# A change to a kernel

A Trainium2 kernel in raw Bass. Each change is traced through the code before it is run; then its result is given, and at the end why.

## The inputs

The reference program's inputs, by name, type and shape:

~~~text
L0_attn_x: float32 [8, 512, 128]
L0_attn_qkv_w: float32 [384, 128]
L0_attn_qkv_b: float32 [384]
L0_attn_proj_w: float32 [128, 128]
L0_attn_proj_b: float32 [128]
L0_ffn_Wqkv: float32 [6, 128, 3072]
L0_ffn_q_scale: float32 [6, 64]
L0_ffn_k_scale: float32 [6, 64]
L0_ffn_Wo: float32 [6, 1024, 128]
L0_ffn_ln_g: float32 [6, 128]
L0_ffn_ln_b: float32 [6, 128]
L0_ffn_W1: float32 [6, 128, 682]
L0_ffn_b1: float32 [6, 682]
L0_ffn_W2: float32 [6, 341, 128]
L0_ffn_b2: float32 [6, 128]
~~~

## The kernel

This version passes the check below. Parts that the changes do not touch are left out, as marked.

~~~python
import numpy as np
import concourse.bass as bass
from concourse import mybir
from contextlib import ExitStack
F32 = mybir.dt.float32
BF16 = mybir.dt.bfloat16
ALU = mybir.AluOpType
ACT = mybir.ActivationFunctionType
AX = mybir.AxisListType
D = 128
B = 8
S = 512
T = S // 128
HEADS = 16
LAYERS = 6
HD = D // HEADS
A_SCALE = 1.0 / float(np.sqrt(HD))
ROWS = 64
WD = 64
INNER = HEADS * WD
WIN = 32
HALF = 8
STEPS = 2 * T
QK_SCALE = 8.0
MASKED = -1.0e30
FF = 341
FC = [128, 128, FF - 256]
EPS = 1e-5
NVEC = 9
def flat(ap):
    return ap.rearrange("p a b -> p (a b)")
def program(nc, xT, a_wT, a_b, a_pT, a_pb, a_rope, win_rope, masks, ident_in,
            wqkv, wo, w1, w2, vecs, qk_scale, outT):
    ctx = ExitStack()
    with ctx:
        def sem(name):
            return ctx.enter_context(nc.semaphore(name))
        def sb(stack, name, shape, dt=F32):
            return stack.enter_context(nc.sbuf_tensor(name, shape, dt))
        def ps(stack, name, shape, dt=F32):
            return stack.enter_context(nc.psum_tensor(name, shape, dt))
# ... lines 42 to 44 left out
        ident = sb(ctx, "ident", [128, 128])
        ident_bf = sb(ctx, "ident_bf", [128, 128], BF16)
        mean_w = sb(ctx, "mean_w", [128, 128])
        eps_col = sb(ctx, "eps_col", [128, 1])
        mask_bf = sb(ctx, "mask_bf", [128, 128 + 2 * 256], BF16)
# ... lines 50 to 68 left out
        def alone(engine):
            engine.sem_inc(waited, 1)
# ... lines 71 to 100 left out
        def ln_finish(dve, dst, b0, v, gain=None, bias=None):
# ... lines 102 to 120 left out
        def ln_vector(dve, dst, b0, v, bank, gain=None, bias=None):
# ... lines 122 to 125 left out
        part = ExitStack()
# ... lines 127 to 136 left out
        rest = sb(part, "rest", [128, T, 2 * D])
        qk_st = sb(part, "qk_st", [128, 2, T * HEADS, ROWS], BF16)
        qkT = sb(part, "qkT", [128, 2, 2, HEADS // 2, S], BF16)
        v_a = sb(part, "v_a", [128, 2, T, HEADS, HD + 1])
        mx_a = sb(part, "mx_a", [128, 2, T, 8])
        mx_rest = sb(part, "mx_rest", [128, T, 8])
        mx_st = sb(part, "mx_st", [128, T, 2 * 3 * 4], BF16)
        mx_T = sb(part, "mx_T", [24, S], BF16)
        pT_a = sb(part, "pT_a", [128, 4, S])
        rs_a = sb(part, "rs_a", [128, T, 8])
        ao_t = sb(part, "ao_t", [128, T, D])
        ao_a = sb(part, "ao_a", [128, S])
        s1_psum = ps(part, "s1_psum", [128, 2, S])
        s2_psum = ps(part, "s2_psum", [128, 2, S])
        o_psum = ps(part, "o_psum", [128, 2, S])
        tr_psum = ps(part, "tr_psum", [128, 2, S], BF16)
        m_psum = ps(part, "m_psum", [128, S])
# ... lines 154 to 156 left out
        a_qkv = sem("a_qkv")
        a_v = sem("a_v")
# ... lines 159 to 162 left out
        rest_ready = sem("rest_ready")
        part2_ready = sem("part2_ready")
        parts_ready = sem("parts_ready")
        fill_done = sem("fill_done")
        fill_read = sem("fill_read")
        s1_done = sem("s1_done")
        max_done = sem("max_done")
        mx_step = sem("mx_step")
        mt_done = sem("mt_done")
        mt_read = sem("mt_read")
        mt_in = sem("mt_in")
        s2_done = sem("s2_done")
        p_ready = sem("p_ready")
        pv_a = sem("pv_a")
        rs_ready = sem("rs_ready")
        ao_ready = sem("ao_ready")
        aot_done = sem("aot_done")
        aot_read = sem("aot_read")
        a_out = sem("a_out")
        a_done = sem("a_done")
        UNITS1 = [(0, [0, 1, 2, 3])] + [(1, [0, 1]), (1, [2, 3])] + [(j, [e]) for j in (2, 3) for e in range(4)]
        UNITS2 = [(k, [e]) for k in (0, 1) for e in range(4)] + [(2, [0, 1]), (2, [2, 3])] + [(3, [0, 1, 2, 3])]
        NQ = len(UNITS1)
        NU = 4 * NQ
        def unit(units, p):
            quad = p // NQ
            return (quad // 2, quad % 2) + units[p % NQ]
        Q_PARTS = (slice(0, 3), slice(4, 6), slice(3, 4))
        K_PARTS = (slice(2, 5), slice(1, 6, 4), slice(0, 1))
        MROW = 6 * HD
# ... lines 193 to 198 left out
        def places(ap):
            return ap.rearrange("p (j h) r d -> p j h r d", h=HEADS)
        def since(engine, semaphore, value):
            if not (isinstance(value, int) and value < 1):
                engine.wait_ge(semaphore, value)
        def fills_before(t):
            return 0 if isinstance(t, int) and t < -1 else 8 * t + 12
        def maxima_before(t):
            return 2 * t + 2
        def slots(engine, slot):
            slot(-2, 0, True, False, False)
            slot(-1, 1, True, True, False)
            with engine.Fori(0, B // 2 - 1) as pair:
                slot(pair * 2, 0, True, True, True)
                slot(pair * 2 + 1, 1, True, True, True)
            slot(B - 2, 0, False, True, True)
            slot(B - 1, 1, False, False, True)
        FILL_AT = (1, 3, 5, 7)
        PROJ_AT = (2, 4, 6, 8)
        MAXIMA_AT = NU // 2 + 7
        PART1_AT = 20
        with nc.Block() as block:
            @block.sync
            def _(sp):
                sp.dma_start(x1[:, :, :], xT).then_inc(x_in, 16)
                sp.dma_start(ident[:, :], ident_in).then_inc(const_in, 16)
                sp.dma_start(mask_f[:, :], masks).then_inc(const_in, 16)
                sp.dma_start(w_qkv_a[:, :], a_wT).then_inc(const_in, 16)
                sp.dma_start(bias_a[:, :], a_b.partition_broadcast(128)).then_inc(const_in, 16)
                sp.dma_start(w_proj_a[:, :], a_pT).then_inc(const_in, 16)
                sp.dma_start(bias_proj[:, :], a_pb).then_inc(const_in, 16)
                sp.dma_start(rope_a[:, :, :, :], a_rope).then_inc(const_in, 16)
                def slot(t, parity, prep, one, two):
                    if one:
                        for g in range(2):
                            sp.wait_ge(mt_read, maxima_before(t) + g + 1)
                            for par in range(2):
                                r = 64 * par + MROW
                                sp.dma_start(qkT[r:r + 3, 1 - parity, 0, 4 * g:4 * g + 4, :],
                                             mx_T[12 * par:12 * par + 12, :]).then_inc(mt_in, 16)
                slots(sp, slot)
            @block.gpsimd
            def _(pool):
                pool.memset(mean_w[:, :], 1.0 / D).then_inc(const_ready, 1)
                pool.memset(eps_col[:, :], EPS).then_inc(const_ready, 1)
                pool.memset(v_a[:, :, :, :, :], 1.0).then_inc(const_ready, 1)
                pool.memset(qk_st[:, 0, :, :], 0.0).then_inc(const_ready, 1)
                pool.memset(qk_st[:, 1, :, :], -1.0).then_inc(const_ready, 1)
                pool.wait_ge(const_in, 7 * 16)
                pool.tensor_copy(ident_bf[:, :], ident[:, :]).then_inc(const_ready, 1)
                pool.tensor_copy(mask_bf[:, :], mask_f[:, :]).then_inc(const_ready, 1)
                pool.wait_ge(const_ready, 7)
                def slot(t, parity, prep, one, two):
                    if one:
                        pool.wait_ge(ao_ready, 2 * t + 2)
                        alone(pool)
                        pool.tensor_copy(v_a[:, 1 - parity, :, :, 0:HD],
                                         qkv_a[:, :, 2 * D:3 * D].rearrange("p j (h d) -> p j h d", d=HD)).then_inc(a_v, 1)
                    if prep:
                        s = t + 2
                        half = HD // 2
                        qk = qkv_a[:, :, 0:2 * D].rearrange("p j (h d) -> p j h d", d=HD)
                        ra = rot_a[:, :, :].rearrange("p j (h d) -> p j h d", d=HD)
                        rb = rot_b[:, :, :].rearrange("p j (h d) -> p j h d", d=HD)
                        def table(i, lo, hi):
                            return rope_a[:, :, i, lo:hi].unsqueeze(2).broadcast_to([128, T, 2 * HEADS, hi - lo])
                        pool.wait_ge(a_qkv, 4 * s + 4)
                        since(pool, parts_ready, 2 * s)
                        alone(pool)
                        pool.tensor_tensor(ra, qk, table(0, 0, HD), ALU.mult).then_inc(a_rota, 1)
                        pool.tensor_tensor(rb[:, :, :, 0:half], qk[:, :, :, half:HD], table(1, half, HD), ALU.mult).then_inc(a_rotb, 1)
                        pool.tensor_tensor(rb[:, :, :, half:HD], qk[:, :, :, 0:half], table(1, 0, half), ALU.mult).then_inc(a_rotb, 1)
                        pool.wait_ge(a_rota, s + 1)
                        pool.wait_ge(a_rotb, 2 * s + 2)
                        alone(pool)
                        pool.tensor_tensor(rot_a[:, :, :], rot_a[:, :, :], rot_b[:, :, :], ALU.add).then_inc(a_rope_done, 1)
                        pool.wait_ge(part1_ready, 2 * s + 2)
                        pool.wait_ge(a_rope_done, s + 1)
                        alone(pool)
                        for i in range(2):
                            pool.tensor_tensor(by_head(rest, i), by_head(rot_a, i),
                                               places(st_part(i, 0))[:, :, :, 0, :], ALU.subtract).then_inc(rest_ready, 1)
                        pool.wait_ge(rest_ready, 2 * s + 2)
                        alone(pool)
                        for i in range(2):
                            pool.tensor_copy(places(st_part(i, 1))[:, :, :, 0, :], by_head(rest, i)).then_inc(part2_ready, 1)
                            pool.tensor_copy(places(st_part(i, 1))[:, :, :, 1, :], by_head(rest, i)).then_inc(part2_ready, 1)
                        pool.wait_ge(part2_ready, 4 * s + 4)
                        alone(pool)
                        for i in range(2):
                            pool.tensor_tensor(places(st_part(i, 2))[:, :, :, 0, :], by_head(rest, i),
                                               places(st_part(i, 1))[:, :, :, 0, :], ALU.subtract).then_inc(parts_ready, 1)
                slots(pool, slot)
            @block.scalar
            def _(act):
# ... lines 294 to 298 left out
                act.wait_ge(ln_done, B)
                def slot(t, parity, prep, one, two):
                    fills = fills_before(t)
                    def read_fill(n, buf, g):
                        act.wait_ge(fill_done, fills + n + 1)
                        pr = 4 * g + 2 * (n % 2)
                        act.activation(qkT[:, buf, (n // 2) % 2, pr:pr + 2, :], tr_psum[:, :, :], ACT.Copy).then_inc(fill_read, 1)
                    def read_maxima(g):
                        n = maxima_before(t) + g
                        act.wait_ge(mt_done, n + 1)
                        since(act, mt_in, 32 * n)
                        act.activation(mx_T[:, :], tr_psum[0:24, 0, :], ACT.Copy).then_inc(mt_read, 1)
                    if prep:
                        since(act, a_proj, 4 * (t + 2))
                        alone(act)
                        act.activation(xa[:, :], xn[:, t + 2, :], ACT.Copy).then_inc(a_x, 1)
                    for p in range(NU):
                        if two:
                            _, _, k, es = unit(UNITS2, p)
                            w = len(es) * 128 * (T - k)
                            act.wait_ge(s2_done, t * NU + p + 1)
                            act.wait_ge(pv_a, t * NU + p + 1)
                            alone(act)
                            act.activation(pT_a[:, p % 4, 0:w], s2_psum[:, p % 2, 0:w], ACT.Exp, scale=A_SCALE).then_inc(p_ready, 1)
                        if one and p - 1 in FILL_AT:
                            read_fill(FILL_AT.index(p - 1), 1 - parity, 1)
                        if one and p == MAXIMA_AT + 1:
                            read_maxima(0)
                        if prep and p == PART1_AT:
                            act.wait_ge(a_rope_done, t + 3)
                            alone(act)
                            for i in range(2):
                                for r in range(3):
                                    ins = act.activation(places(st_part(i, 0))[:, :, :, r, :], by_head(rot_a, i), ACT.Copy)
                                ins.then_inc(part1_ready, 1)
                    if prep:
                        for n in range(3):
                            read_fill(4 * one + n, parity, 0)
                    if one:
                        read_maxima(1)
                    if two:
                        act.wait_ge(aot_done, t + 1)
                        act.activation(ao_a[:, :], m_psum[:, :], ACT.Copy).then_inc(aot_read, 1)
                    if prep:
                        read_fill(4 * one + 3, parity, 0)
                slots(act, slot)
                act.wait_ge(a_done, B + 1)
                with act.Fori(0, B // 2) as pair:
                    b0 = pair * 2
                    ln_scalar(act, x1, b0, b0 + B, ln_bank)
            @block.tensor
            def _(pe):
# ... lines 351 to 354 left out
                    ln_tensor(pe, b0, ln_bank)
                pe.wait_ge(ln_done, B)
                def slot(t, parity, prep, one, two):
                    fills, maxima = fills_before(t), maxima_before(t)
                    def rows(par):
                        return slice(ROWS * par, ROWS * par + ROWS)
                    def row_scores(p):
                        g, par, j, es = unit(UNITS1, p)
                        w = 128 * (j + 1)
                        if p in (0, 2 * NQ):
                            since(pe, fill_read, fills if p == 0 else fills + 4)
                        since(pe, max_done, (t + 1) * NU + p - 1)
                        alone(pe)
                        for i, e in enumerate(es):
                            nc.tensor.matmul(s1_psum[:, p % 2, w * i:w * i + w],
                                             qkT[rows(par), 1 - parity, 0, 4 * g + e, 128 * j:128 * j + 128],
                                             qkT[rows(par), 1 - parity, 1, 4 * g + e, 0:w], start=i == 0, stop=False)
                        for i, e in enumerate(es):
                            ins = nc.tensor.matmul(s1_psum[:, p % 2, w * i + w - 128:w * i + w], ident_bf[:, :],
                                                   mask_bf[:, 0:128], start=False, stop=e == es[-1])
                        ins.then_inc(s1_done, 1)
                    def column_scores(p):
                        g, par, k, es = unit(UNITS2, p)
                        w = 128 * (T - k)
                        if p in (0, 2 * NQ):
                            pe.wait_ge(mt_in, 32 * (2 * t + g + 1))
                        pe.wait_ge(p_ready, t * NU + p + 1)
                        alone(pe)
                        for i, e in enumerate(es):
                            nc.tensor.matmul(s2_psum[:, p % 2, w * i:w * i + w],
                                             qkT[rows(par), parity, 1, 4 * g + e, 128 * k:128 * k + 128],
                                             qkT[rows(par), parity, 0, 4 * g + e, 128 * k:S], start=i == 0, stop=False)
                        for i, e in enumerate(es):
                            ins = nc.tensor.matmul(s2_psum[:, p % 2, w * i:w * i + 128], mask_bf[:, 0:128],
                                                   ident_bf[:, :], start=False, stop=e == es[-1])
                        ins.then_inc(s2_done, 1)
                    def values(p):
                        g, par, k, es = unit(UNITS2, p)
                        w = 128 * (T - k)
                        if p == 0:
                            pe.wait_ge(a_v, t + 1)
                        if p in (0, 2 * NQ):
                            pe.wait_ge(ao_ready, 2 * t + g + 1)
                        pe.wait_ge(p_ready, t * NU + p + 3)
                        alone(pe)
                        for i, e in enumerate(es):
                            h = 2 * e + par
                            first, last = p % (2 * NQ) == 0, p % (2 * NQ) == 2 * NQ - 1 and e == es[-1]
                            for j in range(k, T):
                                at = w * i + 128 * (j - k)
                                c = (j * 8 + h) * (HD + 1)
                                ins = nc.tensor.matmul(o_psum[:, g, c:c + HD + 1], pT_a[:, p % 4, at:at + 128],
                                                       v_a[:, parity, k, 8 * g + h, :],
                                                       start=first and j == k, stop=last and j == T - 1)
                        ins.then_inc(pv_a, 1)
                    def bank_free(n_fills, n_maxima):
                        since(pe, fill_read, fills + n_fills)
                        since(pe, mt_read, maxima + n_maxima)
                    def fill(n, g, before, n_maxima):
                        bank_free(before + n, n_maxima)
                        alone(pe)
                        pr = 4 * g + 2 * (n % 2)
                        for c in range(2):
                            for j in range(T):
                                at = HEADS * j + 2 * (pr + c)
                                ins = nc.tensor.transpose(tr_psum[:, c, 128 * j:128 * j + 128],
                                                          qk_st[:, n // 2, at:at + 2, :], ident_bf[:, :])
                        ins.then_inc(fill_done, 1)
                    def transpose_maxima(g, before):
                        bank_free(before, g)
                        pe.wait_ge(mx_step, 5 * (maxima + g + 1))
                        alone(pe)
                        for j in range(T):
                            ins = nc.tensor.transpose(tr_psum[0:24, 0, 128 * j:128 * j + 128], mx_st[:, j, :], ident_bf[:, :])
                        ins.then_inc(mt_done, 1)
                    def project(j):
                        if j == 0:
                            pe.wait_ge(a_x, t + 3)
                            since(pe, a_done, t + 1)
                        else:
                            pe.wait_ge(a_qkv, 4 * (t + 2) + j)
                        alone(pe)
                        nc.tensor.matmul(m_psum[:, 0:3 * D], xa[:, 128 * j:128 * j + 128], w_qkv_a[:, :],
                                         start=True, stop=True).then_inc(a_proj, 1)
                    early = 4 * one
                    for p in range(NU):
                        if one:
                            row_scores(p)
                        if two:
                            column_scores(p)
                            if p >= 2:
                                values(p - 2)
                        if one and p in FILL_AT:
                            fill(FILL_AT.index(p), 1, 0, 0)
                        if prep and p in PROJ_AT:
                            project(PROJ_AT.index(p))
                        if one and p == MAXIMA_AT:
                            transpose_maxima(0, 4)
                    if prep:
                        pe.wait_ge(parts_ready, 2 * (t + 3))
                        fill(0, 0, early, one)
                    if two:
                        values(NU - 2)
                    if prep:
                        fill(1, 0, early, one)
                    if two:
                        values(NU - 1)
                    if prep:
                        fill(2, 0, early, one)
                    if one:
                        transpose_maxima(1, early + 3 * prep)
                    if two:
                        pe.wait_ge(ao_ready, 2 * t + 4)
                        if prep:
                            pe.wait_ge(a_qkv, 4 * (t + 3))
                        else:
                            pe.wait_ge(a_done, t + 1)
                        alone(pe)
                        for j in range(T):
                            ins = nc.tensor.transpose(m_psum[:, 128 * j:128 * j + 128], ao_t[:, j, :], ident[:, :])
                        ins.then_inc(aot_done, 1)
                    if prep:
                        fill(3, 0, early, 2 * one)
                    if two:
                        pe.wait_ge(aot_read, t + 1)
                        alone(pe)
                        nc.tensor.matmul(m_psum[:, :], w_proj_a[:, :], ao_a[:, :], start=True, stop=True).then_inc(a_out, 1)
                slots(pe, slot)
                pe.wait_ge(a_done, B + 1)
                with pe.Fori(0, B // 2) as pair:
                    b0 = pair * 2
                    ln_tensor(pe, b0 + B, ln_bank)
            @block.vector
            def _(dve):
# ... lines 489 to 492 left out
                    b0 = pair * 2
                    ln_vector(dve, xn, b0, b0, ln_bank)
                dve.sem_inc(a_done, 1)
                dve.sem_inc(ao_ready, 2)
                dve.sem_inc(p_ready, 2)
                dve.sem_inc(pv_a, 4)
                def slot(t, parity, prep, one, two):
                    def maximum(p):
                        g, par, j, es = unit(UNITS1, p)
                        n, w = len(es), 128 * (j + 1)
                        dve.wait_ge(s1_done, (t + 1) * NU + p + 1)
                        alone(dve)
                        at = 4 * par + es[0]
                        dve.tensor_reduce(mx_a[:, g, j, at:at + n], s1_psum[:, p % 2, 0:n * w].rearrange("p (e w) -> p e w", w=w),
                                          AX.X, ALU.max).then_inc(max_done, 1)
                    def split_maxima(g, step):
                        n = maxima_before(t) + g
                        m = mx_a[:, g, :, :].rearrange("p j (a e) -> p j a e", e=4)
                        rest4 = mx_rest[:, :, :].rearrange("p j (a e) -> p j a e", e=4)
                        parts = mx_st[:, :, :].rearrange("p j (a c e) -> p j a c e", a=2, c=3)
                        if step == 0:
                            since(dve, mt_done, n)
                            dve.wait_ge(max_done, (t + 1) * NU + 2 * NQ * (g + 1))
                        else:
                            dve.wait_ge(mx_step, 5 * n + step)
                        alone(dve)
                        if step % 2 == 0:
                            src = m if step == 0 else rest4
                            ins = dve.tensor_copy(parts[:, :, :, step // 2, :], src)
                        else:
                            src = m if step == 1 else rest4
                            ins = dve.tensor_tensor(rest4, src, parts[:, :, :, step // 2, :], ALU.subtract)
                        ins.then_inc(mx_step, 1)
                    def normalise(g):
                        dve.wait_ge(pv_a, t * NU + 2 * NQ * (g + 1) + 4)
                        dve.wait_ge(ao_ready, 2 * t + g + 2)
                        alone(dve)
                        o = o_psum[:, g, 0:T * 8 * (HD + 1)].rearrange("p (j h d) -> p j h d", j=T, h=8)
                        dve.reciprocal(rs_a[:, :, :], o[:, :, :, HD]).then_inc(rs_ready, 1)
                        dve.wait_ge(rs_ready, 2 * t + g + 1)
                        alone(dve)
                        dve.tensor_tensor(ao_t[:, :, 64 * g:64 * g + 64].rearrange("p j (h d) -> p j h d", d=HD),
                                          o[:, :, :, 0:HD], rs_a[:, :, :].unsqueeze(3).broadcast_to([128, T, 8, HD]),
                                          ALU.mult).then_inc(ao_ready, 1)
                    since(dve, mx_step, 5 * maxima_before(t))
                    for p in range(NU):
                        if two and p == 2 * NQ + 2:
                            normalise(0)
                        if one:
                            maximum(p)
                            if 0 <= p - 2 * NQ < 5:
                                split_maxima(0, p - 2 * NQ)
                        if prep and p - 1 in PROJ_AT:
# ... lines 546 to 549 left out
                            alone(dve)
                            dve.tensor_tensor(qkv_a[:, j, :], m_psum[:, 0:3 * D], bias_a[:, :], ALU.add).then_inc(a_qkv, 1)
                    if one:
                        for step in range(5):
                            split_maxima(1, step)
                    if two:
                        normalise(1)
                        dve.wait_ge(a_out, t + 1)
                        alone(dve)
                        dve.scalar_tensor_tensor(x1[:, t, :], m_psum[:, :], bias_proj[:, :], x1[:, t, :],
                                                 ALU.add, ALU.add).then_inc(a_done, 1)
                slots(dve, slot)
                with dve.Fori(0, B // 2) as pair:
# ... lines 563 to 565 left out
        part = ExitStack()
# ... lines 567 to 588 left out
        pr = sb(part, "pr", [128, 2, HALF, WD])
# ... lines 590 to 641 left out
        ATT_IN = 3 * 16
        FFN_IN = 3 * 16
        HW = HALF * WD
# ... lines 645 to 647 left out
        HEAD, BODY, TAIL = range(3)
        LAG = 3
# ... lines 650 to 814 left out
                def scores(base, i):
                    j, g = i // 2, i % 2
                    pe.wait_ge(t_read, 2 * (base + i) + 2)
                    first = 128 + (0 if j == 0 else 256)
                    for par in range(2):
                        nc.tensor.matmul(s_psum[:, par, 0:256], ident_bf[:, :], mask_bf[:, first:first + 256],
                                         start=True, stop=False)
                    for par in range(2):
                        r = slice(64 * par, 64 * par + 64)
                        for c in range(4):
                            for w in range(4):
                                ins = nc.tensor.matmul(s_psum[32 * w:32 * w + 32, par, 64 * c:64 * c + 64],
                                                       qT[r, i % 2, c, 32 * w:32 * w + 32],
                                                       kT[r, 4 * g + c, 128 * j + 32 * w:128 * j + 32 * w + 64],
                                                       start=False, stop=c == 3)
                    ins.then_inc(s_done, 1)
# ... lines 831 to 836 left out
                def values(base, i, par):
                    n = base + i
                    pe.wait_ge(pt_read, n + 1)
                    pe.wait_ge(proj_read, 4 * n + 6)
                    alone(pe)
                    r = slice(64 * par, 64 * par + 64)
                    for c in range(4):
                        for w in range(4):
                            ins = nc.tensor.matmul(ov_psum[32 * w:32 * w + 32, par, 64 * c:64 * c + 64],
                                                   pT[r, i % 2, 128 * c + 32 * w:128 * c + 32 * w + 32],
                                                   v_t[r, i % 4, w, 64 * c:64 * c + 64], start=True, stop=True)
                    if par:
                        ins.then_inc(pv_done, 1)
# ... lines 850 to 1047 left out
    scale = base[None, :] ** ((t - f(S // 2)) / f(WIN // 2))[:, None]
    c, s = np.cos(ang), np.sin(ang)
    rows = []
# ... lines 1051 to 1054 left out
def mask_tables():
# ... lines 1056 to 1059 left out
    first = ok & ~((q[:, None] < WIN) & (k < WIN))
    w = [np.tile(np.where(m, 0.0, MASKED), (1, 4)) for m in (first, ok)]
    return np.concatenate([causal] + w, 1).astype(np.float32)
def kernel(**inputs):
# ... lines 1064 to 1086 left out
    for name, v in arrays.items():
        feed[name] = np.ascontiguousarray(v)
        args.append(nc.dram_tensor("in_" + name, feed[name].shape, mybir.dt.from_np(feed[name].dtype), kind="ExternalInput").ap())
    out = nc.dram_tensor("out_t", (D, B, S), F32, kind="ExternalOutput").ap()
# ... lines 1091 to 1094 left out
~~~

## The check

Each version is built for the chip and then run in the instruction-level simulator with its race detector on. The run must end, and the outputs must be finite and agree with the reference within bounds. A version can fail by a data race, a semaphore race, a deadlock, NaN or inf, wrong values, a read of memory that it has not written, or a refusal by the build. The simulator fills memory that was never written with NaN and refuses most reads of bytes that still belong to an earlier tile. The race detector takes semaphore waits and drains, with what follows from them, as order. Queue order serves between TensorE's matmuls and transposes, except in the row-tile case below; on another engine it does not order a compute instruction's write after an earlier compute instruction's read, whatever the distance. It also counts as data races, when nothing orders them, two engines on one PSUM bank and 32-partition quadrant, reads included; two matmuls from different row tiles of one tiling mode into one bank and quadrant; and two Pool instructions in which different Q7 cores both read or both write the same 16 partitions, the cores being counted from each operand's start partition. A wait on an engine's compute instruction covers its earlier compute instructions. Most reads of SBUF or PSUM bytes last written under another tensor's name are refused, padding included.

## Change 1, to the kernel above

~~~diff
--- before.py
+++ after.py
@@ -137,13 +137,14 @@
         rest = sb(part, "rest", [128, T, 2 * D])
         qk_st = sb(part, "qk_st", [128, 2, T * HEADS, ROWS], BF16)
         qkT = sb(part, "qkT", [128, 2, 2, HEADS // 2, S], BF16)
-        v_a = sb(part, "v_a", [128, 2, T, HEADS, HD + 1])
+        v_a = sb(part, "v_a", [128, 2, T, HEADS, 32])
         mx_a = sb(part, "mx_a", [128, 2, T, 8])
         mx_rest = sb(part, "mx_rest", [128, T, 8])
         mx_st = sb(part, "mx_st", [128, T, 2 * 3 * 4], BF16)
         mx_T = sb(part, "mx_T", [24, S], BF16)
-        pT_a = sb(part, "pT_a", [128, 4, S])
-        rs_a = sb(part, "rs_a", [128, T, 8])
+        pT_a = [sb(part, f"pT_a{k}", [128, 4, S - 128 * k]) for k in range(T)]
+        o_a = sb(part, "o_a", [128, 2, S])
+        rs_a = sb(part, "rs_a", [128, T, 4])
         ao_t = sb(part, "ao_t", [128, T, D])
         ao_a = sb(part, "ao_a", [128, S])
         s1_psum = ps(part, "s1_psum", [128, 2, S])
@@ -163,17 +164,17 @@
         rest_ready = sem("rest_ready")
         part2_ready = sem("part2_ready")
         parts_ready = sem("parts_ready")
-        fill_done = sem("fill_done")
-        fill_read = sem("fill_read")
+        tr_done = sem("tr_done")
+        tr_read = sem("tr_read")
         s1_done = sem("s1_done")
         max_done = sem("max_done")
         mx_step = sem("mx_step")
-        mt_done = sem("mt_done")
-        mt_read = sem("mt_read")
         mt_in = sem("mt_in")
         s2_done = sem("s2_done")
         p_ready = sem("p_ready")
         pv_a = sem("pv_a")
+        o_read = sem("o_read")
+        ot_a = sem("ot_a")
         rs_ready = sem("rs_ready")
         ao_ready = sem("ao_ready")
         aot_done = sem("aot_done")
@@ -184,9 +185,10 @@
         UNITS2 = [(k, [e]) for k in (0, 1) for e in range(4)] + [(2, [0, 1]), (2, [2, 3])] + [(3, [0, 1, 2, 3])]
         NQ = len(UNITS1)
         NU = 4 * NQ
+        LAST = {3: 0, 7: 1, 9: 2, 10: 3}
         def unit(units, p):
             quad = p // NQ
-            return (quad // 2, quad % 2) + units[p % NQ]
+            return (quad // 2, (quad + (units is UNITS2)) % 2) + units[p % NQ]
         Q_PARTS = (slice(0, 3), slice(4, 6), slice(3, 4))
         K_PARTS = (slice(2, 5), slice(1, 6, 4), slice(0, 1))
         MROW = 6 * HD
@@ -202,9 +204,7 @@
             if not (isinstance(value, int) and value < 1):
                 engine.wait_ge(semaphore, value)
         def fills_before(t):
-            return 0 if isinstance(t, int) and t < -1 else 8 * t + 12
-        def maxima_before(t):
-            return 2 * t + 2
+            return 0 if isinstance(t, int) and t < -1 else 10 * t + 14
         def slots(engine, slot):
             slot(-2, 0, True, False, False)
             slot(-1, 1, True, True, False)
@@ -231,7 +231,7 @@
                 def slot(t, parity, prep, one, two):
                     if one:
                         for g in range(2):
-                            sp.wait_ge(mt_read, maxima_before(t) + g + 1)
+                            sp.wait_ge(tr_read, fills_before(t) + (5, 9)[g])
                             for par in range(2):
                                 r = 64 * par + MROW
                                 sp.dma_start(qkT[r:r + 3, 1 - parity, 0, 4 * g:4 * g + 4, :],
@@ -250,7 +250,7 @@
                 pool.wait_ge(const_ready, 7)
                 def slot(t, parity, prep, one, two):
                     if one:
-                        pool.wait_ge(ao_ready, 2 * t + 2)
+                        pool.wait_ge(ao_ready, 4 * t + 4)
                         alone(pool)
                         pool.tensor_copy(v_a[:, 1 - parity, :, :, 0:HD],
                                          qkv_a[:, :, 2 * D:3 * D].rearrange("p j (h d) -> p j h d", d=HD)).then_inc(a_v, 1)
@@ -299,15 +299,20 @@
                 act.wait_ge(ln_done, B)
                 def slot(t, parity, prep, one, two):
                     fills = fills_before(t)
-                    def read_fill(n, buf, g):
-                        act.wait_ge(fill_done, fills + n + 1)
+                    late = 5 * one
+                    def read_fill(at, n, buf, g):
+                        act.wait_ge(tr_done, fills + at + 1)
                         pr = 4 * g + 2 * (n % 2)
-                        act.activation(qkT[:, buf, (n // 2) % 2, pr:pr + 2, :], tr_psum[:, :, :], ACT.Copy).then_inc(fill_read, 1)
+                        act.activation(qkT[:, buf, n // 2, pr:pr + 2, :], tr_psum[:, :, :], ACT.Copy).then_inc(tr_read, 1)
                     def read_maxima(g):
-                        n = maxima_before(t) + g
-                        act.wait_ge(mt_done, n + 1)
-                        since(act, mt_in, 32 * n)
-                        act.activation(mx_T[:, :], tr_psum[0:24, 0, :], ACT.Copy).then_inc(mt_read, 1)
+                        act.wait_ge(tr_done, fills + (5, 9)[g])
+                        since(act, mt_in, 32 * (2 * t + 2 + g))
+                        act.activation(mx_T[:, :], tr_psum[0:24, 0, :], ACT.Copy).then_inc(tr_read, 1)
+                    def read_output(quad):
+                        act.wait_ge(pv_a, 16 * t + 4 * quad + 8)
+                        act.wait_ge(ot_a, 4 * t + quad + 1)
+                        alone(act)
+                        act.activation(o_a[:, quad % 2, :], o_psum[:, quad % 2, :], ACT.Copy).then_inc(o_read, 1)
                     if prep:
                         since(act, a_proj, 4 * (t + 2))
                         alone(act)
@@ -315,13 +320,17 @@
                     for p in range(NU):
                         if two:
                             _, _, k, es = unit(UNITS2, p)
-                            w = len(es) * 128 * (T - k)
+                            n, w, quad = len(es), 128 * (T - k), p // NQ
+                            if quad and p % NQ == 2:
+                                read_output(quad - 1)
                             act.wait_ge(s2_done, t * NU + p + 1)
-                            act.wait_ge(pv_a, t * NU + p + 1)
+                            act.wait_ge(pv_a, 16 * t + 4 * quad + k + 1)
                             alone(act)
-                            act.activation(pT_a[:, p % 4, 0:w], s2_psum[:, p % 2, 0:w], ACT.Exp, scale=A_SCALE).then_inc(p_ready, 1)
+                            act.activation(flat(pT_a[k][:, es[0]:es[0] + n, :]), s2_psum[:, p % 2, 0:n * w], ACT.Exp,
+                                           scale=A_SCALE).then_inc(p_ready, 1)
                         if one and p - 1 in FILL_AT:
-                            read_fill(FILL_AT.index(p - 1), 1 - parity, 1)
+                            n = FILL_AT.index(p - 1)
+                            read_fill(n, n, 1 - parity, 1)
                         if one and p == MAXIMA_AT + 1:
                             read_maxima(0)
                         if prep and p == PART1_AT:
@@ -333,14 +342,16 @@
                                 ins.then_inc(part1_ready, 1)
                     if prep:
                         for n in range(3):
-                            read_fill(4 * one + n, parity, 0)
+                            read_fill(late + n, n, parity, 0)
                     if one:
                         read_maxima(1)
                     if two:
+                        read_output(3)
+                    if prep:
+                        read_fill(late + 3 + one, 3, parity, 0)
+                    if two:
                         act.wait_ge(aot_done, t + 1)
                         act.activation(ao_a[:, :], m_psum[:, :], ACT.Copy).then_inc(aot_read, 1)
-                    if prep:
-                        read_fill(4 * one + 3, parity, 0)
                 slots(act, slot)
                 act.wait_ge(a_done, B + 1)
                 with act.Fori(0, B // 2) as pair:
@@ -355,78 +366,87 @@
                     ln_tensor(pe, b0, ln_bank)
                 pe.wait_ge(ln_done, B)
                 def slot(t, parity, prep, one, two):
-                    fills, maxima = fills_before(t), maxima_before(t)
+                    fills, late = fills_before(t), 5 * one
                     def rows(par):
                         return slice(ROWS * par, ROWS * par + ROWS)
-                    def row_scores(p):
-                        g, par, j, es = unit(UNITS1, p)
-                        w = 128 * (j + 1)
-                        if p in (0, 2 * NQ):
-                            since(pe, fill_read, fills if p == 0 else fills + 4)
-                        since(pe, max_done, (t + 1) * NU + p - 1)
+                    def scores(p):
+                        if one:
+                            g1, par1, j, es1 = unit(UNITS1, p)
+                            w1 = 128 * (j + 1)
+                            if p % (2 * NQ) == 0:
+                                since(pe, tr_read, fills + 4 * g1)
+                            since(pe, max_done, t * NU + (NU + p - 1))
+                        if two:
+                            g2, par2, k, es2 = unit(UNITS2, p)
+                            w2 = 128 * (T - k)
+                            if p % (2 * NQ) == 0:
+                                pe.wait_ge(mt_in, 32 * (2 * t + g2 + 1))
+                            pe.wait_ge(p_ready, t * NU + p + 1)
                         alone(pe)
-                        for i, e in enumerate(es):
-                            nc.tensor.matmul(s1_psum[:, p % 2, w * i:w * i + w],
-                                             qkT[rows(par), 1 - parity, 0, 4 * g + e, 128 * j:128 * j + 128],
-                                             qkT[rows(par), 1 - parity, 1, 4 * g + e, 0:w], start=i == 0, stop=False)
-                        for i, e in enumerate(es):
-                            ins = nc.tensor.matmul(s1_psum[:, p % 2, w * i + w - 128:w * i + w], ident_bf[:, :],
-                                                   mask_bf[:, 0:128], start=False, stop=e == es[-1])
-                        ins.then_inc(s1_done, 1)
-                    def column_scores(p):
-                        g, par, k, es = unit(UNITS2, p)
-                        w = 128 * (T - k)
-                        if p in (0, 2 * NQ):
-                            pe.wait_ge(mt_in, 32 * (2 * t + g + 1))
-                        pe.wait_ge(p_ready, t * NU + p + 1)
+                        if one:
+                            q, k_ = (qkT[rows(par1), 1 - parity, i, :, :] for i in range(2))
+                            for i, e in enumerate(es1):
+                                nc.tensor.matmul(s1_psum[:, p % 2, w1 * i:w1 * i + w1], q[:, 4 * g1 + e, 128 * j:128 * j + 128],
+                                                 k_[:, 4 * g1 + e, 0:w1], start=i == 0, stop=False)
+                        if two:
+                            q, k_ = (qkT[rows(par2), parity, i, :, :] for i in range(2))
+                            for i, e in enumerate(es2):
+                                nc.tensor.matmul(s2_psum[:, p % 2, w2 * i:w2 * i + w2], k_[:, 4 * g2 + e, 128 * k:128 * k + 128],
+                                                 q[:, 4 * g2 + e, 128 * k:S], start=i == 0, stop=False)
+                        if one:
+                            for i, e in enumerate(es1):
+                                ins = nc.tensor.matmul(s1_psum[:, p % 2, w1 * i + w1 - 128:w1 * i + w1], ident_bf[:, :],
+                                                       mask_bf[:, 0:128], start=False, stop=e == es1[-1])
+                            ins.then_inc(s1_done, 1)
+                        if two:
+                            for i, e in enumerate(es2):
+                                ins = nc.tensor.matmul(s2_psum[:, p % 2, w2 * i:w2 * i + 128], mask_bf[:, 0:128],
+                                                       ident_bf[:, :], start=False, stop=e == es2[-1])
+                            ins.then_inc(s2_done, 1)
+                    def values(last):
+                        quad, k = last // NQ, LAST[last % NQ]
+                        g, par = quad // 2, (quad + 1) % 2
+                        if quad == 0 and k == 0:
+                            pe.wait_ge(a_v, t + 1)
+                        if k == 0:
+                            pe.wait_ge(o_read, 4 * t + quad + 1)
+                        pe.wait_ge(p_ready, t * NU + last + 3)
                         alone(pe)
-                        for i, e in enumerate(es):
-                            nc.tensor.matmul(s2_psum[:, p % 2, w * i:w * i + w],
-                                             qkT[rows(par), parity, 1, 4 * g + e, 128 * k:128 * k + 128],
-                                             qkT[rows(par), parity, 0, 4 * g + e, 128 * k:S], start=i == 0, stop=False)
-                        for i, e in enumerate(es):
-                            ins = nc.tensor.matmul(s2_psum[:, p % 2, w * i:w * i + 128], mask_bf[:, 0:128],
-                                                   ident_bf[:, :], start=False, stop=e == es[-1])
-                        ins.then_inc(s2_done, 1)
-                    def values(p):
-                        g, par, k, es = unit(UNITS2, p)
-                        w = 128 * (T - k)
-                        if p == 0:
-                            pe.wait_ge(a_v, t + 1)
-                        if p in (0, 2 * NQ):
-                            pe.wait_ge(ao_ready, 2 * t + g + 1)
-                        pe.wait_ge(p_ready, t * NU + p + 3)
+                        for e in range(4):
+                            ins = nc.tensor.matmul(o_psum[32 * e:32 * e + 32, quad % 2, 128 * k:S],
+                                                   v_a[:, parity, k, 8 * g + 2 * e + par, :], pT_a[k][:, e, :],
+                                                   start=k == 0, stop=k == T - 1)
+                        ins.then_inc(pv_a, 1)
+                    def output(quad):
+                        pe.wait_ge(o_read, 4 * t + quad + 3)
+                        if quad == 0 and prep:
+                            pe.wait_ge(a_qkv, 4 * (t + 3))
+                        elif quad == 0:
+                            pe.wait_ge(a_done, t + 1)
+                        else:
+                            pe.wait_ge(ao_ready, 4 * t + quad + 4)
                         alone(pe)
-                        for i, e in enumerate(es):
-                            h = 2 * e + par
-                            first, last = p % (2 * NQ) == 0, p % (2 * NQ) == 2 * NQ - 1 and e == es[-1]
-                            for j in range(k, T):
-                                at = w * i + 128 * (j - k)
-                                c = (j * 8 + h) * (HD + 1)
-                                ins = nc.tensor.matmul(o_psum[:, g, c:c + HD + 1], pT_a[:, p % 4, at:at + 128],
-                                                       v_a[:, parity, k, 8 * g + h, :],
-                                                       start=first and j == k, stop=last and j == T - 1)
-                        ins.then_inc(pv_a, 1)
-                    def bank_free(n_fills, n_maxima):
-                        since(pe, fill_read, fills + n_fills)
-                        since(pe, mt_read, maxima + n_maxima)
-                    def fill(n, g, before, n_maxima):
-                        bank_free(before + n, n_maxima)
+                        for j in range(T):
+                            ins = nc.tensor.transpose(m_psum[:, 128 * j:128 * j + 128], o_a[:, quad % 2, 128 * j:128 * j + 128],
+                                                      ident[:, :])
+                        ins.then_inc(ot_a, 1)
+                    def fill(at, n, g):
+                        since(pe, tr_read, fills + at)
                         alone(pe)
                         pr = 4 * g + 2 * (n % 2)
                         for c in range(2):
                             for j in range(T):
-                                at = HEADS * j + 2 * (pr + c)
+                                r = HEADS * j + 2 * (pr + c)
                                 ins = nc.tensor.transpose(tr_psum[:, c, 128 * j:128 * j + 128],
-                                                          qk_st[:, n // 2, at:at + 2, :], ident_bf[:, :])
-                        ins.then_inc(fill_done, 1)
-                    def transpose_maxima(g, before):
-                        bank_free(before, g)
-                        pe.wait_ge(mx_step, 5 * (maxima + g + 1))
+                                                          qk_st[:, n // 2, r:r + 2, :], ident_bf[:, :])
+                        ins.then_inc(tr_done, 1)
+                    def transpose_maxima(g):
+                        since(pe, tr_read, fills + (4, 8)[g])
+                        pe.wait_ge(mx_step, 5 * (2 * t + g + 3))
                         alone(pe)
                         for j in range(T):
                             ins = nc.tensor.transpose(tr_psum[0:24, 0, 128 * j:128 * j + 128], mx_st[:, j, :], ident_bf[:, :])
-                        ins.then_inc(mt_done, 1)
+                        ins.then_inc(tr_done, 1)
                     def project(j):
                         if j == 0:
                             pe.wait_ge(a_x, t + 3)
@@ -436,46 +456,42 @@
                         alone(pe)
                         nc.tensor.matmul(m_psum[:, 0:3 * D], xa[:, 128 * j:128 * j + 128], w_qkv_a[:, :],
                                          start=True, stop=True).then_inc(a_proj, 1)
-                    early = 4 * one
                     for p in range(NU):
-                        if one:
-                            row_scores(p)
-                        if two:
-                            column_scores(p)
-                            if p >= 2:
-                                values(p - 2)
+                        if one or two:
+                            scores(p)
+                        if two and p >= 2 and (p - 2) % NQ in LAST:
+                            values(p - 2)
+                        if two and p >= NQ and p % NQ == 4:
+                            output(p // NQ - 1)
                         if one and p in FILL_AT:
-                            fill(FILL_AT.index(p), 1, 0, 0)
+                            fill(FILL_AT.index(p), FILL_AT.index(p), 1)
                         if prep and p in PROJ_AT:
                             project(PROJ_AT.index(p))
                         if one and p == MAXIMA_AT:
-                            transpose_maxima(0, 4)
+                            transpose_maxima(0)
                     if prep:
                         pe.wait_ge(parts_ready, 2 * (t + 3))
-                        fill(0, 0, early, one)
+                        fill(late + 0, 0, 0)
                     if two:
                         values(NU - 2)
                     if prep:
-                        fill(1, 0, early, one)
+                        fill(late + 1, 1, 0)
                     if two:
                         values(NU - 1)
                     if prep:
-                        fill(2, 0, early, one)
+                        fill(late + 2, 2, 0)
                     if one:
-                        transpose_maxima(1, early + 3 * prep)
+                        transpose_maxima(1)
                     if two:
-                        pe.wait_ge(ao_ready, 2 * t + 4)
-                        if prep:
-                            pe.wait_ge(a_qkv, 4 * (t + 3))
-                        else:
-                            pe.wait_ge(a_done, t + 1)
+                        output(3)
+                    if prep:
+                        fill(late + 3 + one, 3, 0)
+                    if two:
+                        pe.wait_ge(ao_ready, 4 * t + 8)
                         alone(pe)
                         for j in range(T):
                             ins = nc.tensor.transpose(m_psum[:, 128 * j:128 * j + 128], ao_t[:, j, :], ident[:, :])
                         ins.then_inc(aot_done, 1)
-                    if prep:
-                        fill(3, 0, early, 2 * one)
-                    if two:
                         pe.wait_ge(aot_read, t + 1)
                         alone(pe)
                         nc.tensor.matmul(m_psum[:, :], w_proj_a[:, :], ao_a[:, :], start=True, stop=True).then_inc(a_out, 1)
@@ -493,25 +509,27 @@
                     b0 = pair * 2
                     ln_vector(dve, xn, b0, b0, ln_bank)
                 dve.sem_inc(a_done, 1)
-                dve.sem_inc(ao_ready, 2)
+                dve.sem_inc(ao_ready, 4)
+                dve.sem_inc(o_read, 2)
+                dve.sem_inc(ot_a, 2)
                 dve.sem_inc(p_ready, 2)
                 dve.sem_inc(pv_a, 4)
                 def slot(t, parity, prep, one, two):
                     def maximum(p):
                         g, par, j, es = unit(UNITS1, p)
                         n, w = len(es), 128 * (j + 1)
-                        dve.wait_ge(s1_done, (t + 1) * NU + p + 1)
+                        dve.wait_ge(s1_done, t * NU + (NU + p + 1))
                         alone(dve)
                         at = 4 * par + es[0]
                         dve.tensor_reduce(mx_a[:, g, j, at:at + n], s1_psum[:, p % 2, 0:n * w].rearrange("p (e w) -> p e w", w=w),
                                           AX.X, ALU.max).then_inc(max_done, 1)
                     def split_maxima(g, step):
-                        n = maxima_before(t) + g
+                        n = 2 * t + 2 + g
                         m = mx_a[:, g, :, :].rearrange("p j (a e) -> p j a e", e=4)
                         rest4 = mx_rest[:, :, :].rearrange("p j (a e) -> p j a e", e=4)
                         parts = mx_st[:, :, :].rearrange("p j (a c e) -> p j a c e", a=2, c=3)
                         if step == 0:
-                            since(dve, mt_done, n)
+                            since(dve, tr_done, fills_before(t) + (-1, 5)[g])
                             dve.wait_ge(max_done, (t + 1) * NU + 2 * NQ * (g + 1))
                         else:
                             dve.wait_ge(mx_step, 5 * n + step)
@@ -523,21 +541,22 @@
                             src = m if step == 1 else rest4
                             ins = dve.tensor_tensor(rest4, src, parts[:, :, :, step // 2, :], ALU.subtract)
                         ins.then_inc(mx_step, 1)
-                    def normalise(g):
-                        dve.wait_ge(pv_a, t * NU + 2 * NQ * (g + 1) + 4)
-                        dve.wait_ge(ao_ready, 2 * t + g + 2)
+                    def normalise(quad):
+                        g, par = quad // 2, (quad + 1) % 2
+                        dve.wait_ge(ot_a, 4 * t + quad + 3)
+                        dve.wait_ge(ao_ready, 4 * t + quad + 4)
                         alone(dve)
-                        o = o_psum[:, g, 0:T * 8 * (HD + 1)].rearrange("p (j h d) -> p j h d", j=T, h=8)
+                        o = m_psum[:, :].rearrange("p (j e d) -> p j e d", j=T, e=4)
                         dve.reciprocal(rs_a[:, :, :], o[:, :, :, HD]).then_inc(rs_ready, 1)
-                        dve.wait_ge(rs_ready, 2 * t + g + 1)
+                        dve.wait_ge(rs_ready, 4 * t + quad + 1)
                         alone(dve)
-                        dve.tensor_tensor(ao_t[:, :, 64 * g:64 * g + 64].rearrange("p j (h d) -> p j h d", d=HD),
-                                          o[:, :, :, 0:HD], rs_a[:, :, :].unsqueeze(3).broadcast_to([128, T, 8, HD]),
+                        dst = ao_t[:, :, 64 * g:64 * g + 64].rearrange("p j (e a d) -> p j e a d", a=2, d=HD)[:, :, :, par, :]
+                        dve.tensor_tensor(dst, o[:, :, :, 0:HD], rs_a[:, :, :].unsqueeze(3).broadcast_to([128, T, 4, HD]),
                                           ALU.mult).then_inc(ao_ready, 1)
-                    since(dve, mx_step, 5 * maxima_before(t))
+                    since(dve, mx_step, 5 * (2 * t + 2))
                     for p in range(NU):
-                        if two and p == 2 * NQ + 2:
-                            normalise(0)
+                        if two and p >= NQ and p % NQ == 5:
+                            normalise(p // NQ - 1)
                         if one:
                             maximum(p)
                             if 0 <= p - 2 * NQ < 5:
@@ -553,7 +572,7 @@
                         for step in range(5):
                             split_maxima(1, step)
                     if two:
-                        normalise(1)
+                        normalise(3)
                         dve.wait_ge(a_out, t + 1)
                         alone(dve)
                         dve.scalar_tensor_tensor(x1[:, t, :], m_psum[:, :], bias_proj[:, :], x1[:, t, :],
~~~

### Trace

1. Hunks in order.
 - Tensors: `v_a` goes from 9 to 32 columns per head. `pT_a` becomes four tensors, `o_a` is new and `rs_a` shrinks.
 - Semaphores: `tr_done`/`tr_read` replace the fill and `mt_done`/`mt_read` pairs. `o_read` and `ot_a` are new.
 - `LAST` is added and `unit` swaps `par` for `UNITS2`.
 - `fills_before` becomes `10 * t + 14`, and `maxima_before` goes.
 - sync waits `tr_read`; Pool waits `ao_ready` at `4 * t + 4`.
 - scalar: `read_fill`, `read_maxima` and `read_output` are renumbered or new. The exponential writes `pT_a[k]`.
 - tensor: merged `scores`, `values` per key block into `o_psum` column tiles, `output`, `fill`, and `transpose_maxima` with constants.
 - vector: new initial increments; `normalise` runs per quad from `m_psum`.

2. Space. `v_a` grows 128*23*4 = 11776 bytes. `pT_a` goes from 8192 to 4*(512+384+256+128)*4 = 20480, which is +12288. `o_a` adds 4096 and `rs_a` drops 64. Growth is 28096 bytes. The tensors whose shapes are printed or inferable (x1 and xn 16384 each, qkT 32768, qk_st 16384, and so on) come to about 158000 of roughly 212992. Some declarations are left out, so the total cannot be closed; nothing printed points to overflow. PSUM stays at 2+2+2+1+1 = 8 banks.

3. Values product. `o_psum[32 * e:32 * e + 32, quad % 2, 128 * k:S]` takes a 128x32 stationary operand and S-128k moving columns. The shapes agree, and starts 0/32/64/96 are legal column tiles. Does `start=k == 0` clear a neighbour head? The Trainium skill's PSUM page bounds the cleared region to the bank and the quadrants written, and each e has its own quadrant. k=0 covers all 512 columns, and k=1..3 accumulate on subsets. The unused columns 9..31 of `v_a` hold 1.0 from `pool.memset(v_a...)`, so no unwritten bytes are read.

4. Head mapping. Head `8 * g + 2 * e + par` equals 2*(4g+e)+par, the pair and row half of `qkT`. After the transpose, `m_psum` column 128j+32e+d matches `j=T, e=4`. The sum is at d=8, and the destination offset 8*(2e+par) matches. `values` and `normalise` both use `(quad + 1) % 2`, which agrees with `unit(UNITS2, p)`. Correct.

5. Could the merged scores put different row tiles in one bank? `par1` goes to `s1_psum` and `par2` to `s2_psum`, in different banks. Reuse of s1 bank p%2 at p waits for `max_done` through unit p-2. For s2, `p_ready` (2 initial) at t*NU+p+1 covers the exponential of p-2. Ordered.

6. `pT_a[k]` reuse. Before exp(quad, k), ACT waits `pv_a` at 16t+4quad+k+1. With 4 initial, that is the value just after values(quad-1, k). For t=0, p=11 it needs 5, and values(quad 0, k=0) is issued at p=5. At p=21 it needs 8, and values(quad 0, k=3) is issued at p=12. No cycle here.

7. `o_psum` and `o_a`. `read_output(0)` at p=13 waits `pv_a` 16t+8 (all of quad 0) and `ot_a` 4t+1. values(quad, k=0) waits `o_read` 4t+quad+1, with 2 initial: the read of quad-2, same bank. Reading into `o_a[quad % 2]` waits for transpose quad-2. The counts 4t+quad+3 for `o_read` in `output` and `ot_a` in `normalise` both name the current quad.

8. `m_psum`. Projections are at p=2,4,6,8. `output(0)` at p=15 waits `a_qkv` 4(t+3), all additions done, or `a_done` t+1 without prep. Later outputs wait `ao_ready` 4t+quad+4, which is normalise(quad-1). The final transpose waits 4t+8. Pool's rewrite of `v_a` waits 4t+4, all of slot t-1. Each use is separated by a completion wait.

9. Initial increments: could `o_read` 1 at t=0 be met by different increments? ACT's first increment follows `ot_a >= 1`, which only DVE's `sem_inc(ot_a, 2)` can supply at that point, and that is issued after `sem_inc(o_read, 2)`. Ordered.

10. Count `tr_read` in a normal slot. Slot -2 does fills 0..3, total 4. Slot -1 starts at `fills_before(-1)` = 4 and does four g=1 fills (at 0..3), maxima 0 (at 4), three g=0 fills (`late` = 5: at 5, 6, 7), maxima 1 (at 8) and the last fill (late+3+one = 9). That is ten, total 14 = `fills_before(0)`. Slots 0 to 5 repeat with ten each, so `fills_before(6)` = 74 is exact. In these slots `fills + (4, 8)[g]` and ACT's `(5, 9)[g]` are right.

11. Do those constants hold without prep? `slots` issues `slot(B - 2, 0, False, True, True)`: t=6, `prep` False, `one` True. The PE transposes are fills at p=1,3,5,7 (reads bring `tr_read` to 78) and `transpose_maxima(0)` at p=29 (read brings it to 79). The three fills after the loop stand under `if prep:` and are skipped. Then `if one: transpose_maxima(1)` executes `since(pe, tr_read, fills + (4, 8)[g])`, which waits for 82.

12. Can anything raise `tr_read` from 79 to 82? Its increments are only in ACT's `read_fill` and `read_maxima`. After the loop ACT skips the fills and enters `read_maxima(1)`, waiting `tr_done` at 74+9 = 83. `tr_done` is 79, since only PE's `fill` and `transpose_maxima` raise it. PE waits on ACT and ACT on PE. Sync waits `tr_read` 83 as well. The removed code had `transpose_maxima(1, early + 3 * prep)`, which dropped the three absent fills. The semaphores are new names, so unchanged hidden lines cannot increment them.

13. Remaining slot-6 waits. DVE's split for g=1 waits `tr_done` 74+5 = 79, which is met. DVE then enters `normalise(3)`, which needs PE's `output(3)`, placed after the stuck wait. DVE blocks too. Slot 7 has `one` False and is never reached.

14. Anything earlier? `mx_st` reuse at g=0 waits fills-1, the prior maxima transpose at index 8. `mx_T` reuse waits `mt_in` 32*(2t+2+g), all earlier DMAs. The g=1 fills into `qkT[.., 1 - parity]` follow slot t-1's column scores on PE. The g=0 fills into `parity` come after quads 0 and 1 of the slot. No earlier race appears.

15. Weighing. The stall in slot 6 is certain on every schedule: 79 increments against a wait for 82. Slots -2 to 5 appear clean in the printed lines. The forecast is a deadlock, with PE and ACT waiting on each other at the second maxima transpose of the first slot without prep.

Verdict before the run: it deadlocks (chance of passing: 3 in 100).

### Result

The version deadlocked.

~~~text
DeadlockException: Deadlock detected!
simulate(): machine quiescent with 5 timeline(s) still parked — deadlock:
  Core 0: ACT waits for PE, PE waits for ACT.
  The program has branches, so an instruction said to be still to come may never run.
  Core 0: ACT is stuck at I-1383 (EventSemaphore, just before kernel.py:310): tr_done (Sem124) is 79 and must be >= 83. PE I-4370 (Matmult, kernel.py:448) would add 1, but comes 4 instructions after I-4366, where PE is stuck.
  Core 0: PE is stuck at I-4366 (EventSemaphore, just before kernel.py:448): tr_read (Sem125) is 79 and must be >= 82. ACT I-1384 (Activation, kernel.py:310) would add 1, but comes 1 instruction after I-1383, where ACT is stuck.
  Core 0: PL is stuck at I-6038 (EventSemaphore, just before kernel.py:701): barrier_Pool_Activation_PE_DVE_SP_gather (Sem96) is 0 and must be >= 4. SP I-6035 (Drain, just before kernel.py:685) would add 1, but comes 3 instructions after I-105, where SP is stuck; 7 more instructions would add to it.
  Core 0: SP is stuck at I-105 (DMACopy, kernel.py:237): tr_read (Sem125) is 79 and must be >= 83. ACT I-1384 (Activation, kernel.py:310) would add 1, but comes 1 instruction after I-1383, where ACT is stuck.
  Core 0: DVE is stuck at I-5943 (EventSemaphore, just before kernel.py:550): ot_a (Sem134) is 29 and must be >= 30. PE I-4377 (Matmult, kernel.py:430) would add 1, but comes 9 instructions after I-4366, where PE is stuck; 4 more instructions would add to it.
~~~

## Trying a fix

Steps 11 and 12 found it: PE's 82, ACT's 83 and SP's 83 against 79 all come from constants counting three fills that `prep=False` skips. DVE's `ot_a` 29 and the Pool barrier only follow. All three constants must drop those fills, giving 79, 80 and 80.

~~~diff
--- before.py
+++ after.py
@@ -232,5 +232,5 @@
                     if one:
                         for g in range(2):
-                            sp.wait_ge(tr_read, fills_before(t) + (5, 9)[g])
+                            sp.wait_ge(tr_read, fills_before(t) + (5, 6 + 3 * prep)[g])
                             for par in range(2):
                                 r = 64 * par + MROW
@@ -306,5 +306,5 @@
                         act.activation(qkT[:, buf, n // 2, pr:pr + 2, :], tr_psum[:, :, :], ACT.Copy).then_inc(tr_read, 1)
                     def read_maxima(g):
-                        act.wait_ge(tr_done, fills + (5, 9)[g])
+                        act.wait_ge(tr_done, fills + (5, 6 + 3 * prep)[g])
                         since(act, mt_in, 32 * (2 * t + 2 + g))
                         act.activation(mx_T[:, :], tr_psum[0:24, 0, :], ACT.Copy).then_inc(tr_read, 1)
@@ -442,5 +442,5 @@
                         ins.then_inc(tr_done, 1)
                     def transpose_maxima(g):
-                        since(pe, tr_read, fills + (4, 8)[g])
+                        since(pe, tr_read, fills + (4, 5 + 3 * prep)[g])
                         pe.wait_ge(mx_step, 5 * (2 * t + g + 3))
                         alone(pe)
~~~

In slot 6 PE now waits for 79, which the first maxima read supplies; its transpose raises `tr_done` to 80, and ACT's read then releases SP at 80. With `prep` the values remain 8 and 9. Slot 7 uses neither transpose count, and its `a_v`, `a_done` and `ao_ready` waits come out at 8, 8 and 32, all reachable. No space changes. The remaining risk is a race or value error that the deadlock hid, perhaps behind left-out lines. Chance of passing: 86 in 100.

The patched version passed the check.

The patched version passed, in the simulator and not on a chip. The run confirms the three recounted waits together; no hunk ran alone. The patch cures the fault, adds no extra order and gives up nothing. DVE's `(-1, 5)` needs no mending. `fills_before(7)` gives 84 against a true 80, but slot 7 waits for neither count. The forecast's "8, 8 and 32" is incomplete: slot 7's `ao_ready` waits run from 32 to 36.

## Why change 1 failed

The rule comes from the code: every wait on `tr_done` or `tr_read` names a position in one shared count, and the second maxima transpose is at position 8 only when the three g=0 fills precede it. Before the change, maxima had counts of their own, and `early + 3 * prep` followed the fills. A chip would hang as well: the Trainium skill's page on debugging hangs lists unsatisfiable semaphore waits among the usual causes.

The trace in hindsight. The forecast of the trace was right, and steps 10 to 12 decided it with the counts that the message then showed. Step 13 foresaw DVE blocked in `normalise(3)`. The failing run got through slots -2 to 5 without a report, as steps 5 to 10 and 14 had argued. Step 2 left the space sum open because declarations are left out; the build did produce a program. The patched version shares the layout, column tiles and handshakes of steps 3 to 9, so those held in the check for the final slots too.

To carry over. When separate semaphores are merged into one running count with fixed positions per slot, recount those positions for every flag combination, above all the first slot that omits conditional steps standing before one that still runs.
